# A change to a kernel

A Trainium2 kernel in raw Bass. Each change is traced through the code before it is run; then its result is given, and at the end why.

## The inputs

The reference program's inputs, by name, type and shape:

~~~text
L0_attn_x: float32 [4, 1024, 128]
L0_attn_norm_w: float32 [128]
L0_attn_in_proj_w: float32 [512, 128]
L0_attn_conv_w: float32 [256, 4]
L0_attn_conv_b: float32 [256]
L0_attn_x_proj_w: float32 [48, 256]
L0_attn_dt_proj_w: float32 [256, 16]
L0_attn_dt_proj_b: float32 [256]
L0_attn_A_log: float32 [256, 16]
L0_attn_D: float32 [256]
L0_attn_out_proj_w: float32 [128, 256]
L0_attn_norm_f_w: float32 [128]
L0_ffn_W1: float32 [8, 128, 512]
L0_ffn_b1: float32 [8, 512]
L0_ffn_W2: float32 [8, 512, 128]
L0_ffn_b2: float32 [8, 128]
L0_ffn_gate_W: float32 [128, 8]
L0_ffn_shared_W: float32 [128, 128]
L0_ffn_shared_b: float32 [128]
L0_ffn_gamma: float32 [128]
L0_ffn_beta: float32 [128]
L1_attn_Wq: float32 [16, 128, 8]
L1_attn_bq: float32 [16, 8]
L1_attn_Wk: float32 [16, 128, 8]
L1_attn_bk: float32 [16, 8]
L1_attn_Wv: float32 [16, 128, 8]
L1_attn_bv: float32 [16, 8]
L1_attn_Wo: float32 [128, 128]
L1_attn_bo: float32 [128]
L1_ffn_router_w: float32 [128, 64]
L1_ffn_w1: float32 [64, 128, 128]
L1_ffn_w2: float32 [64, 64, 128]
~~~

## The kernel

This version passes the check below. Parts that the changes do not touch are left out, as marked.

~~~python
from contextlib import ExitStack
import numpy as np
import concourse.bass as bass
from concourse import mybir
F32 = mybir.dt.float32
F32R = mybir.dt.float32r
BF16 = mybir.dt.bfloat16
I32 = mybir.dt.int32
U32 = mybir.dt.uint32
ALU = mybir.AluOpType
ACT = mybir.ActivationFunctionType
AX = mybir.AxisListType
P = 128
# ... lines 14 to 16 left out
CH = 512
NCH = T // CH
EPS = 1e-5
LN_EXP = "natural_log_exp_and_others"
# ... lines 21 to 41 left out
        for lo in range(0, rows.shape[0], step):
# ... lines 43 to 45 left out
def mamba_front(nc, io, keep):
    XN, U, DT, G, XT = keep["XN"], keep["U"], keep["DT"], keep["G"], keep["XT"]
    with ExitStack() as ctx:
        sb = lambda n, s, d=F32: ctx.enter_context(nc.sbuf_tensor("a_" + n, s, d))
        sem = lambda n: ctx.enter_context(nc.semaphore(n))
        bank = lambda n: ctx.enter_context(nc.psum_tensor(n, [P, CH], F32))
# ... lines 52 to 56 left out
        L = sb("L", [P, 2, 2, CH])
# ... lines 58 to 69 left out
        eps, one, ident, selw = keep["eps"], keep["one"], keep["ident"], keep["selw"]
# ... lines 71 to 74 left out
        s_w = sem("a_weights")
# ... lines 76 to 98 left out
        s_l = sem("a_ln_dt")
# ... lines 100 to 220 left out
        def _(dve):
# ... lines 222 to 228 left out
            def conv(b, h):
# ... lines 230 to 232 left out
                for k in range(TAPS):
                    for c in range(2):
# ... lines 235 to 238 left out
                        else:
                            dve.wait_ge(s_tap, i * (2 * TAPS - 2) + 2 * (k - 1) + c + 1)
                            ins = nc.vector.scalar_tensor_tensor(out=out, in0=src, scalar=conv_w[:, c, k:k + 1],
# ... lines 242 to 321 left out
def mamba_scan(nc, io, keep):
# ... lines 323 to 327 left out
    with ExitStack() as ctx:
        sb = lambda n, s, d=F32: ctx.enter_context(nc.sbuf_tensor("s_" + n, s, d))
        sem = lambda n: ctx.enter_context(nc.semaphore(n))
        bank = lambda n: ctx.enter_context(nc.psum_tensor(n, [P, CH], F32))
        sel = sb("sel", [P, 2 * NST, P], F32R)
        ident, selw = keep["ident"], keep["selw"]
# ... lines 334 to 347 left out
        ps_y = [bank(f"ps_y{c}") for c in range(2)]
        s_w = sem("s_weights")
# ... lines 350 to 365 left out
        s_m, s_mc, s_mi = sem("s_b_spread_early"), sem("s_b_copied"), sem("s_input_by_pool")
# ... lines 367 to 554 left out
def mamba_back(nc, io, keep):
    XN, U, XT, X1 = keep["XN"], keep["U"], keep["XT"], keep["X1"]
    ones, ident, eps = keep["ones"], keep["ident"], keep["eps"]
    with ExitStack() as ctx:
        sb = lambda n, s, d=F32: ctx.enter_context(nc.sbuf_tensor("k_" + n, s, d))
        def sem(n):
            keep["used_too"].append(ctx.enter_context(nc.semaphore("k_" + n)))
            return keep["used_too"][-1]
        banks = lambda n: [ctx.enter_context(nc.psum_tensor(f"k_{n}{k}", [P, CH], F32)) for k in range(2)]
        z_w, out_w, norm_w = keep["back_w"]
        s_w = keep["s_kw"]
# ... lines 566 to 573 left out
        s_z, s_sz, s_g, s_ce, s_o, s_t, s_sq, s_m = (sem(n) for n in (
# ... lines 575 to 679 left out
        sb = lambda n, s, d=F32: ctx.enter_context(nc.sbuf_tensor("m_" + n, s, d))
# ... lines 681 to 687 left out
NT = T // P
PER = CH // P
E0 = 8
HID = 512
HM = HID // P
BIG = 1e30
GROUPS = ((0, 8), (8, 24), (24, 32))
NGR = len(GROUPS)
GBLK = [2 * (hi - lo) + E0 - 1 for lo, hi in GROUPS]
KMAX = max(hi - lo for lo, hi in GROUPS)
QUADS = [(g, j, min(PER, GBLK[g] - j)) for g in range(NGR) for j in range(0, GBLK[g], PER)]
NQ = len(QUADS)
FIRSTB = [sum(n for _, _, n in QUADS[:q]) for q in range(NQ + 1)]
NBLK = FIRSTB[NQ]
QOF = [q for q in range(NQ) for _ in range(QUADS[q][2])]
GQ = [[q for q in range(NQ) if QUADS[q][0] == g] for g in range(NGR)]
GOF = [next(g for g, (lo, hi) in enumerate(GROUPS) if lo <= t < hi) for t in range(NT)]
# ... lines 705 to 711 stand in the diff
    return ap.unsqueeze(2).broadcast_to([ap.shape[0], ap.shape[1], n])
def row_wide(ap, n):
    return ap.unsqueeze(1).broadcast_to([ap.shape[0], n, ap.shape[1]])
def turns(q, ring):
    return q // ring + 1
def projection_weights(keep):
    flat = keep["over"][:].rearrange("p t e -> p (t e)")
    return [flat[:, j * P:(j + 1) * P] for j in range(3)], flat[:, 3 * P:3 * P + 2], flat[:, 4 * P:5 * P]
def ffn(nc, io, keep):
    X1, X2, X2t, ident = keep["X1"], keep["X2"], keep["X2t"], keep["ident"]
    xs, s_xz = keep["xs"], keep["s_xz"]
    ys = [nc.dram_tensor(f"expert_rows_out{g}", [GBLK[g] * P, P], F32).ap() for g in range(NGR)]
    with ExitStack() as ctx:
        sb = lambda n, s, d=F32: ctx.enter_context(nc.sbuf_tensor("f_" + n, s, d))
        def sem(n):
            keep["used_too"].append(ctx.enter_context(nc.semaphore("f_" + n)))
            return keep["used_too"][-1]
        bank = lambda n: ctx.enter_context(nc.psum_tensor("f_" + n, [P, CH], F32))
        ACC = X2t
        X1t = sb("X1t", [P, NT, P])
        gate_w = sb("gate_w", [P, E0])
        sh_w = sb("sh_w", [P, P])
        sh_b = sb("sh_b", [P, P])
        b2big = sb("b2big", [P, NT // 2, P])
        gamma = sb("gamma", [P, P])
        beta = sb("beta", [P, P])
        L = sb("L", [P, NT, E0])
# ... lines 739 to 745 stand in the diff
        comb = sb("comb", [P, NT, E0])
        combT = sb("combT", [P, 2, P])
# ... lines 748 to 766 stand in the diff
        ended = sb("ended", [1, NBLK, E0])
        eidf = sb("eidf", [1, NBLK])
        eid = sb("eid", [1, NBLK], I32)
# ... lines 770 to 774 left out
        HT = sb("HT", [P, RH, HM, P])
        YB = sb("YB", [P, RY, PER, P])
        YG = sb("YG", [P, RG, 2, P])
        stats = sb("stats", [P, NT, 6])
# ... lines 779 to 784 stand in the diff
        s_w, s_b2, s_z, s_k, s_lg, s_sh, s_tr = (sem(n) for n in (
            "weights", "b2_loaded", "b2_zeroed", "constants", "logits", "shared", "x_turned"))
        s_l, s_gelu, s_x1t, s_rt, s_d, s_exp, s_m, s_rk = (sem(n) for n in (
            "logits_copied", "shared_gelu", "x_token_major", "route", "difference", "gate_exp", "mask", "ranks"))
        s_ix, s_ei, s_cb, s_ct, s_ctc, s_b2m, s_shb, s_a0 = (sem(n) for n in (
            "slots", "block_experts", "comb", "comb_t", "comb_t_copied", "b2_sum", "shared_bias", "acc_begun"))
        s_sc = keep["s_dispatched"]
        s_xl = [sem(f"rows_loaded{r}") for r in range(RXS)]
        s_ew = [sem(f"expert_weights{r}") for r in range(RW)]
        s_ys = [sem(f"rows_stored{r}") for r in range(RY)]
        s_g = keep["s_gathered"]
        s_xt, s_xc, s_h, s_ht, s_y, s_yc = (sem(n) for n in (
            "rows_turned", "rows_copied", "hidden", "hidden_gelu", "expert_out", "out_copied"))
        s_add, s_ln, s_v, s_sq, s_fin, s_x2, s_x2c = (sem(n) for n in (
            "rows_added", "norm", "variance", "root", "x2_token_major", "x2_transposed", "x2_copied"))
# ... lines 800 to 805 stand in the diff
                (gate_w[:], io["gate_w"]), (sh_w[:], io["sh_w"]),
                (sh_b[:], io["sh_b"].rearrange("(a n) -> a n", a=1).broadcast_to([P, P])),
                (gamma[:], io["gamma"].rearrange("(a n) -> a n", a=1).broadcast_to([P, P])),
                (beta[:], io["beta"].rearrange("(a n) -> a n", a=1).broadcast_to([P, P])),
            ):
                sp.dma_start(dst, src).then_inc(s_w, 16)
# ... lines 812 to 814 left out
            for t in range(NT // 2):
                sp.dma_start(b2big[t * E0:(t + 1) * E0, t, :], io["b2"]).then_inc(s_b2, 16)
            def rows_in(q):
                g, j, n = QUADS[q]
                if j == 0:
                    sp.wait_ge(s_sc[g], 16 * 2 * (GROUPS[g][1] - GROUPS[g][0]))
                if q >= RXS:
                    sp.wait_ge(s_xt, q - RXS + 1)
                sp.dma_start(XS[:, q % RXS, 0:n, :], xs[g][j * P:(j + n) * P, :].rearrange("(a p) n -> p a n", p=P)).then_inc(s_xl[q % RXS], 16)
            def weights(k):
# ... lines 825 to 830 stand in the diff
            sp.wait_ge(s_ei, 1)
            for k in range(RW):
# ... lines 833 to 835 left out
            for q in range(NQ):
                for k in range(max(FIRSTB[q], RW), FIRSTB[q + 1]):
# ... lines 838 to 848 left out
        def _(pool):
            nc.gpsimd.iota(iota_i[:], pattern=[[0, NT], [1, E0]], base=0, channel_multiplier=0).then_inc(s_k, 1)
            nc.gpsimd.memset(trif[:], 0.0).then_inc(s_k, 1)
# ... lines 852 to 862 stand in the diff
            nc.gpsimd.memset(b2big[:], 0.0).then_inc(s_z, 1)
            pool.wait_ge(s_xz, filled(keep, s_xz))
# ... lines 865 to 871 stand in the diff
                                                in_=X1t[:, t, :], in_offset=None, bounds_check=GBLK[g] * P - 1,
                                                oob_is_err=False).then_inc(s_sc[g], 16)
            def gather(g):
                lo, hi = GROUPS[g]
                for r in range(RY):
                    done = [q for q in range(GQ[g][-1] + 1) if q % RY == r]
                    pool.wait_ge(s_ys[r], 16 * len(done))
                for t in range(lo, hi):
                    if t >= RG:
                        pool.wait_ge(s_add, 2 * PER * ((t - RG) // PER + 1))
                    for r in range(2):
                        pool.indirect_dma_start(out=YG[:, t % RG, r, :], out_offset=None, in_=ys[g],
                                                in_offset=bass.IndirectOffsetOnAxis(ap=idx_s[:, r, t:t + 1].bitcast(U32), axis=0),
                                                bounds_check=GBLK[g] * P - 1, oob_is_err=False).then_inc(s_g[t % RG], 16)
# ... lines 886 to 889 left out
            gather(1)
# ... lines 891 to 907 stand in the diff
                if k >= RH:
                    act.wait_ge(s_y, k - RH + 1)
                for m in range(HM):
                    nc.scalar.activation(HT[:, k % RH, m, :], ps_h[k % RH][:, m * P:(m + 1) * P], ACT.Gelu,
# ... lines 912 to 917 left out
            def root(g, nth):
                act.wait_ge(s_v, 2 * g + nth)
                part = rstd[:, GROUPS[g][0]:GROUPS[g][1]]
                nc.scalar.activation(part, part, ACT.Sqrt).then_inc(s_sq, 1)
# ... lines 922 to 932 left out
            for i in range(NCH):
                act.wait_ge(s_x2, i + 1)
                nc.scalar.activation(chunk(X2, i), ps_t[i % 2][:], ACT.Copy).then_inc(s_x2c, 1)
        @block.vector
        def _(dve):
            n = 0
            def link(ins):
                nonlocal n
                n += 1
                ins.then_inc(s_rt, 1)
                dve.wait_ge(s_rt, n)
            def also(ins):
# ... lines 945 to 1019 stand in the diff
                if q >= 2:
                    dve.wait_ge(s_h, FIRSTB[q - 1])
                cols = QUADS[q][2] * P
                nc.vector.tensor_copy(XT[:, q % 2, 0:cols], ps_t[q % 2][:, 0:cols]).then_inc(s_xc, 1)
            def out_copy(q):
                dve.wait_ge(s_y, FIRSTB[q + 1])
                if q >= RY:
                    dve.wait_ge(s_ys[q % RY], 16 * turns(q - RY, RY))
                cols = QUADS[q][2] * P
                nc.vector.tensor_copy(YB[:, q % RY].rearrange("p a n -> p (a n)")[:, 0:cols], ps_y[q % 2][:, 0:cols]).then_inc(s_yc, 1)
# ... lines 1030 to 1039 left out
            def variance(g, done):
                part = slice(*GROUPS[g])
                dve.wait_ge(s_ln, done)
                nc.vector.tensor_scalar(rstd[:, part], mv[:, part, 1], EPS, None, ALU.add).then_inc(s_v, 1)
            def inverse(g, nth):
                part = slice(*GROUPS[g])
                dve.wait_ge(s_sq, 2 * g + nth)
                dve.wait_ge(s_ln, mark(nc.vector.reciprocal(rstd[:, part], rstd[:, part])))
            def combine(i):
                tiles = range(i * PER, (i + 1) * PER)
                g = GOF[i * PER]
                part = slice(i * PER, (i + 1) * PER)
                dve.wait_ge(s_sc[g], 16 * 2 * (GROUPS[g][1] - GROUPS[g][0]))
# ... lines 1053 to 1068 left out
            def residual(g):
                tiles = range(*GROUPS[g])
# ... lines 1071 to 1083 left out
            def normalise(g):
                inverse(g, 2)
                for t in range(*GROUPS[g]):
                    nc.vector.tensor_scalar(ACC[:, t, :], ACC[:, t, :], mv[:, t, 0:1], rstd[:, t:t + 1],
                                            ALU.subtract, ALU.mult).then_inc(s_fin, 1)
            rows_copy(0)
# ... lines 1090 to 1095 stand in the diff
                    variance(0, combine(1))
                elif q == BESIDE + 2:
                    residual(0)
                elif q == BESIDE + 3:
                    normalise(0)
                elif q == NQ - 1:
# ... lines 1102 to 1110 left out
            normalise(2)
        @block.tensor
# ... lines 1113 to 1148 stand in the diff
                    pe.wait_ge(s_xc, q - 1)
                for a in range(QUADS[q][2]):
                    mm = nc.tensor.transpose(ps_t[q % 2][:, a * P:(a + 1) * P], XS[:, q % RXS, a, :], ident[:])
                mm.then_inc(s_xt, 1)
            def up(k):
                q = QOF[k]
# ... lines 1155 to 1157 left out
                if k >= RH:
                    pe.wait_ge(s_ht, HM * (k - RH + 1))
                for m in range(HM):
                    mm = nc.tensor.matmul(ps_h[k % RH][:, m * P:(m + 1) * P], w1[:, k % RW, m * P:(m + 1) * P], XT[:, q % 2, a * P:(a + 1) * P],
                                          start=True, stop=True)
                mm.then_inc(s_h, 1)
            def down(k):
                q = QOF[k]
                a = k - FIRSTB[q]
# ... lines 1167 to 1173 stand in the diff
                for m in range(HM):
                    mm = nc.tensor.matmul(ps_y[q % 2][:, a * P:(a + 1) * P], HT[:, k % RH, m, :], w2_e[:, m * P:(m + 1) * P],
                                          start=m == 0, stop=m == HM - 1)
                mm.then_inc(s_y, 1)
            pe.wait_ge(s_ix, 1)
            turn(0)
            expert = {}
            pe.wait_ge(s_ei, 1)
# ... lines 1182 to 1187 stand in the diff
            up_and_turn(0)
            up_and_turn(1)
            for k in range(NBLK):
# ... lines 1191 to 1196 stand in the diff
                if i >= 2:
                    pe.wait_ge(s_x2c, i - 1)
                for t in range(PER):
                    mm = nc.tensor.transpose(ps_t[i % 2][:, t * P:(t + 1) * P], ACC[:, i * PER + t, :], ident[:])
# ... lines 1201 to 1221 left out
RP = 4
# ... lines 1223 to 1225 left out
TOPK = 4
CAP = P
SLOTS = E1 * CAP
# ... lines 1229 to 1239 left out
def attn_project(nc, io, keep, dram):
    X2, Vt, Q, K = keep["X2"], keep["Vt"], keep["Q"], keep["K"]
    with ExitStack() as ctx:
        sb = lambda n, s, d=F32: ctx.enter_context(nc.sbuf_tensor("p_" + n, s, d))
        sem = lambda n: ctx.enter_context(nc.semaphore("p_" + n))
        bank = lambda n: ctx.enter_context(nc.psum_tensor("p_" + n, [P, CH], F32))
# ... lines 1246 to 1252 left out
        s_w = keep["s_pw"]
# ... lines 1254 to 1339 left out
GE = 4
NGE = E1 // GE
QTR = NT // BATCH
BEYOND = 1 << 17
IDS, PRB, DST = P, P + TOPK, P + 2 * TOPK
ROW = P + 3 * TOPK
# ... lines 1346 to 1393 left out
def attend_and_route(nc, io, keep, dram, slots):
    Vt, CX, ident, Q, K, s_ld = keep["Vt"], keep["CX"], keep["ident"], keep["Q"], keep["K"], keep["s_ld"]
    X, XM, ex, oh, w2 = keep["X2t"], keep["XM"], keep["over"], keep["oh"], keep["w2"]
    with ExitStack() as ctx:
        sb = lambda n, s, d=F32: ctx.enter_context(nc.sbuf_tensor("t_" + n, s, d))
        sem = lambda n: ctx.enter_context(nc.semaphore("t_" + n))
        bank = lambda n, m=1: ctx.enter_context(nc.psum_tensor("t_" + n, [P, m * CH], F32))
        VG = sb("VG", [P, 2, QT, GH * VW])
        PT = sb("PT", [P, RP, GH, CH])
# ... lines 1403 to 1420 left out
        top = sb("top", [P, QTR, 8])
        idx = sb("idx", [P, QTR, 8], U32)
# ... lines 1423 to 1425 left out
        iota = sb("iota", [P, QTR, E1])
# ... lines 1427 to 1431 left out
        M = sb("M", [P, QTR, E1], BF16)
        tri = sb("tri", [P, P], BF16)
        ones = sb("ones", [P, P], BF16)
        base = sb("base", [P, QTR + 1, E1])
        pos = sb("pos", [P, QTR, E1])
        posj = sb("posj", [P, TOPK, QTR])
        slot = sb("slot", [P, TOPK, QTR])
        past_cap = sb("past_cap", [P, TOPK, QTR])
        idx_s = sb("idx_s", [P, TOPK, NT], I32)
# ... lines 1441 to 1443 left out
        s_m, s_mb = sem("mask_f32"), sem("mask")
# ... lines 1445 to 1447 left out
        s_st, s_exp, s_mk, s_pv, s_vg = (sem(n) for n in ("scores2", "exped", "masked", "context", "v_group"))
        s_ev = sem("context_copied")
        s_dr, s_mq = sem("reciprocal"), sem("max_chain")
        s_zb = keep["s_zb"]
        s_w, s_zw, s_c0, s_bo = (sem(n) for n in ("route_weights", "w2_zeroed", "consts", "bias_added"))
        s_r, s_ln, s_v, s_sq, s_n = (sem(n) for n in ("residual", "norm", "variance", "sqrt", "normed"))
        s_rt, s_if, s_nt, s_e, s_pr, s_rm, s_x, s_sc = (sem(n) for n in (
# ... lines 1455 to 1581 left out
            def turned(q, k):
                for p in range(2):
                    act.wait_ge(s_st, turn_use(q, k) + p + 1)
                    if k:
                        act.wait_ge(s_p1, route_use(q, "out", p) + 1)
                    elif q:
                        act.wait_ge(s_p1, route_use(q - 1, "logits") + 1)
                    nc.scalar.activation(CXT[:, p, :], ps_s[p][:, 0:CH], ACT.Copy).then_inc(s_exp, 1)
# ... lines 1590 to 1625 left out
        def _(dve):
# ... lines 1627 to 1654 left out
            def divide(gi, c, use):
# ... lines 1656 to 1664 left out
                for t in range(PER):
                    ins = nc.vector.tensor_tensor(out[:, t], src[:, t, :, 0:DK], den[:, c, t].unsqueeze(2).broadcast_to([P, GH, DK]), ALU.mult)
                ins.then_inc(s_mx, 1)
            m = l = 0
            def link(ins):
                nonlocal m
                m += 1
                ins.then_inc(s_rt, 1)
                dve.wait_ge(s_rt, m)
            def also(ins):
                nonlocal m
                m += 1
                ins.then_inc(s_rt, 1)
# ... lines 1678 to 1709 left out
            def choose(q, lo, hi):
                tiles = slice(q * QTR + lo, q * QTR + hi)
                dve.wait_ge(s_mx, route_use(q, "logits", lo // PER) + 1 + BANKS1)
                for t in range(lo, hi):
                    also(nc.vector.max(top[:, t, :], LG[:, t, :]))
                yield
                dve.wait_ge(s_rt, m)
                for t in range(lo, hi):
                    also(nc.vector.max_index(idx[:, t, :], top[:, t, :], LG[:, t, :]))
                    if t == PER - 1:
                        yield
                yield
                dve.wait_ge(s_rt, m)
                nc.vector.tensor_copy(idxf[:, lo:hi], idx[:, lo:hi]).then_inc(s_if, 1)
                nc.vector.tensor_tensor(ex[:, tiles, :], LG[:, lo:hi], wide(top[:, lo:hi, 0], E1), ALU.subtract).then_inc(s_e, 1)
                nc.vector.tensor_tensor(ex4[:, lo:hi], top[:, lo:hi, 0:TOPK], wide(top[:, lo:hi, 0], TOPK), ALU.subtract).then_inc(s_e, 1)
                dve.wait_ge(s_if, unit(q, lo) + 1)
                nc.vector.tensor_copy(XM[:, tiles, IDS:IDS + TOPK], idxf[:, lo:hi, 0:TOPK]).then_inc(s_nt, 1)
                yield
                dve.wait_ge(s_pl, TOPK * q)
                for j in range(TOPK):
                    nc.vector.tensor_tensor(oh[:, j, lo:hi], iota[:, lo:hi], wide(idxf[:, lo:hi, j], E1), ALU.is_equal).then_inc(s_oh, 1)
                    if j % 2:
                        yield
                if q + 1 < BATCH:
                    return
                dve.wait_ge(s_oh, TOPK * (unit(q, lo) + 1))
                if lo == 0:
                    dve.wait_ge(s_ov, q)
                for j in range(2):
                    also(nc.vector.tensor_tensor(pair[:, j, lo:hi], oh[:, 2 * j, lo:hi], oh[:, 2 * j + 1, lo:hi], ALU.add))
                yield
                dve.wait_ge(s_rt, m)
                nc.vector.tensor_tensor(M[:, lo:hi], pair[:, 0, lo:hi], pair[:, 1, lo:hi], ALU.add).then_inc(s_rm, 1)
            def counts(q, use, lo, hi):
# ... lines 1745 to 1747 left out
                for t in range(lo, hi):
                    ins = nc.vector.tensor_tensor(base[:, t + 1, :], base[:, t, :], ps_1[use % BANKS1][:, (t - lo) * E1:(t - lo + 1) * E1], ALU.add)
# ... lines 1750 to 1757 left out
            def place(q, lo, hi):
                tiles = slice(q * QTR + lo, q * QTR + hi)
                dve.wait_ge(s_mx, route_use(q, "rank", 2 * (lo // PER) + 1) + 1 + BANKS1)
                if q + 1 < BATCH:
                    for _ in range(7):
                        yield
                    dve.wait_ge(s_pl, TOPK * (q + 1))
                else:
                    for j in range(TOPK):
                        also(nc.vector.tensor_tensor(oh[:, j, lo:hi], oh[:, j, lo:hi], pos[:, lo:hi], ALU.mult))
                    dve.wait_ge(s_rt, m)
                link(nc.vector.tensor_reduce(posj[:, :, lo:hi], oh[:, :, lo:hi], AX.X, ALU.add))
                yield
                experts = idxf[:, lo:hi, 0:TOPK].rearrange("p t j -> p j t")
                sl, pc = slot[:, :, lo:hi], past_cap[:, :, lo:hi]
                link(nc.vector.tensor_scalar(sl, posj[:, :, lo:hi], float(CAP - 1), None, ALU.min))
                link(nc.vector.scalar_tensor_tensor(out=sl, in0=experts, scalar=float(CAP), in1=sl, op0=ALU.mult, op1=ALU.add))
                link(nc.vector.tensor_scalar(pc, posj[:, :, lo:hi], float(CAP), float(BEYOND), ALU.is_ge, ALU.mult))
                link(nc.vector.tensor_tensor(pc, pc, sl, ALU.add))
                nc.vector.tensor_copy(idx_s[:, :, tiles], pc).then_inc(s_x, 1)
                yield
                dve.wait_ge(s_pr, 2 * unit(q, lo) + 2)
                link(nc.vector.tensor_reduce(total[:, lo:hi], ex[:, tiles, :], AX.X, ALU.add))
                link(nc.vector.reciprocal(total[:, lo:hi], total[:, lo:hi]))
                nc.vector.tensor_tensor(XM[:, tiles, PRB:PRB + TOPK], ex4[:, lo:hi], wide(total[:, lo:hi], TOPK), ALU.mult).then_inc(s_nt, 1)
                yield
                link(nc.vector.tensor_tensor(ex[:, tiles, :], ex[:, tiles, :], wide(total[:, lo:hi], E1), ALU.mult))
                link(nc.vector.scalar_tensor_tensor(out=beyond[:, lo:hi], in0=pos[:, lo:hi], scalar=float(CAP), in1=M[:, lo:hi], op0=ALU.is_ge, op1=ALU.mult))
                yield
                nc.vector.tensor_tensor(ex[:, tiles, :], ex[:, tiles, :], beyond[:, lo:hi], ALU.mult).then_inc(s_ov, 1)
# ... lines 1788 to 1929 left out
            def logits(q, use, lo, hi):
                pe.wait_ge(s_exp, turn_use(q, 1) + (hi - 1) // PER + 1 + AHEAD)
                pe.wait_ge(s_mx, use + 1)
                for t in range(lo, hi):
                    mm = nc.tensor.matmul(ps_1[use % BANKS1][:, (t - lo) * E1:(t - lo + 1) * E1], CXT[:, t // PER, t % PER * P:(t % PER + 1) * P], router[:],
                                          start=True, stop=True)
                mm.then_inc(s_p1, 1)
# ... lines 1937 to 1997 left out
        sb = lambda n, s, d=F32: ctx.enter_context(nc.sbuf_tensor("c_" + n, s, d))
# ... lines 1999 to 2003 left out
    ident, w1, w2, over, overT = keep["ident"], keep["w1"], keep["w2"], keep["over"], keep["overT"]
    RX = 4
    with ExitStack() as ctx:
        sb = lambda n, s, d=F32: ctx.enter_context(nc.sbuf_tensor("e_" + n, s, d))
        sem = lambda n: ctx.enter_context(nc.semaphore("e_" + n))
        bank = lambda n: ctx.enter_context(nc.psum_tensor("e_" + n, [P, CH], F32))
        x = sb("x", [P, RX, GE, ROW])
        xT = sb("xT", [P, 2, CH])
        S = sb("S", [P, 2, GE, I1])
# ... lines 2013 to 2019 left out
        mine = sb("mine", [P, RX, GE, 2, TOPK])
# ... lines 2021 to 2023 left out
        ps_h = [bank(f"ps_h{k}") for k in range(2)]
        ps_t = [bank(f"ps_t{k}") for k in range(2)]
        ps_y = [bank(f"ps_y{k}") for k in range(2)]
# ... lines 2027 to 2031 left out
        s_id, s_q, s_nt, s_l, s_ot, s_oc = (sem(n) for n in (
            "ids", "note_chain", "noted", "last_row", "over_turned", "over_copied"))
# ... lines 2034 to 2193 left out
    X, XM, ident, overT = keep["X2t"], keep["XM"], keep["ident"], keep["overT"]
    NP = NT // PER
    with ExitStack() as ctx:
        sb = lambda n, s, d=F32: ctx.enter_context(nc.sbuf_tensor("y_" + n, s, d))
        sem = lambda n: ctx.enter_context(nc.semaphore("y_" + n))
# ... lines 2199 to 2268 left out
    slots = keep["slots"]
# ... lines 2270 to 2272 left out
        flat = lambda lo, hi: QK[:, lo:hi].rearrange("p a j t -> p (a j t)").bitcast(F32)
# ... lines 2274 to 2284 left out
        sb = lambda n, s, d=F32: ctx.enter_context(nc.sbuf_tensor(n, s, d))
# ... lines 2286 to 2294 left out
        keep["slots"] = nc.dram_tensor("slots", [SLOTS, ROW], F32).ap()
# ... lines 2296 to 2314 left out
        gate_w=gated("gate_W"), sh_w=gated("shared_W"), sh_b=gated("shared_b"), gamma=gated("gamma"), beta=gated("beta"),
# ... lines 2316 to 2330 left out
~~~

## The check

Each version is built for the chip and then run in the instruction-level simulator with its race detector on. The run must end, and the outputs must be finite and agree with the reference within bounds. A version can fail by a data race, a semaphore race, a deadlock, NaN or inf, wrong values, a read of memory that it has not written, or a refusal by the build. The simulator fills memory that was never written with NaN and refuses most reads of bytes that still belong to an earlier tile.

## Change 1, to the kernel above

~~~diff
--- before.py
+++ after.py
@@ -705,7 +705,8 @@
 RW = 6
 RXS = 3
 RY = 3
-RH = 4
+RH = 3
+PARTS_OF = ((0, 1), (1, NGR))
 RG = 16
 BESIDE = GQ[1][4]
 def wide(ap, n):
@@ -739,7 +740,6 @@
         iota_i = sb("iota_i", [P, NT, E0], I32)
         iota = sb("iota", [P, NT, E0])
         oh = sb("oh", [P, 2, NT, E0])
-        eq = sb("eq", [P, NT, E0])
         top = sb("top", [P, 2, NT])
         idx = sb("idx", [P, 2, NT])
         wt = sb("wt", [P, 3, NT])
@@ -748,19 +748,22 @@
         trif = sb("trif", [P, P])
         tri = sb("tri", [P, P], BF16)
         onesb = sb("onesb", [P, P], BF16)
-        M = sb("M", [P, E0 * NT], BF16)
-        reset = sb("reset", [P, E0, NT])
+        sizes = [GROUPS[hi - 1][1] - GROUPS[lo][0] for lo, hi in PARTS_OF]
+        by_part = lambda n, shape, d=F32: [sb(f"{n}{p}", shape(nt), d) for p, nt in enumerate(sizes)]
+        eq = by_part("eq", lambda nt: [P, nt, E0])
+        M = by_part("M", lambda nt: [P, E0 * nt], BF16)
+        reset = by_part("reset", lambda nt: [P, E0, nt])
         reset_e = sb("reset_e", [P, NGR, E0])
-        seen = sb("seen", [P, E0, NT])
-        pos = sb("pos", [P, E0, NT])
+        seen = by_part("seen", lambda nt: [P, E0, nt])
+        pos = by_part("pos", lambda nt: [P, E0, nt])
         steps_i = sb("steps_i", [P, KMAX], I32)
         steps = sb("steps", [P, KMAX])
         more = sb("more", [P, NGR, E0, KMAX])
         nblk = sb("nblk", [P, NGR * E0])
         ends = sb("ends", [P, NGR * E0])
         begins = sb("begins", [P, NGR * E0])
-        prod = sb("prod", [P, 2, NT, E0])
-        slot = sb("slot", [P, 2, NT])
+        prod = by_part("prod", lambda nt: [P, 2, nt, E0])
+        slot = by_part("slot", lambda nt: [P, 2, nt])
         idx_s = sb("idx_s", [P, 2, NT], I32)
         blk_i = sb("blk_i", [1, max(GBLK)], I32)
         blk = sb("blk", [1, max(GBLK)])
@@ -779,6 +782,7 @@
         mv = sb("mv", [P, NT, 2])
         rstd = sb("rstd", [P, NT])
         ps_h = [bank(f"ps_h{m}") for m in range(RH)]
+        ps_r = bank("ps_r")
         ps_y = [bank(f"ps_y{k}") for k in range(2)]
         ps_t = [bank(f"ps_t{k}") for k in range(2)]
         s_w2 = sem("w2_loaded")
@@ -800,6 +804,7 @@
         ctx.enter_context(nc.allow_non_contiguous_dma(reason="small per-feature vectors"))
         block = ctx.enter_context(nc.Block())
         view = lambda a: a[:].rearrange("p e t -> p t e")
+        part_of = lambda k: 0 if QUADS[QOF[k]][0] < PARTS_OF[0][1] else 1
         @block.sync
         def _(sp):
             for dst, src in (
@@ -825,6 +830,8 @@
                 if k >= RW:
                     sp.wait_ge(s_y, k - RW + 1)
                 r = k % RW
+                if k == FIRSTB[GQ[1][0]]:
+                    sp.wait_ge(s_ei, 2)
                 one_e = bass.ds(sp.value_load(eid[0:1, k:k + 1], min_val=0, max_val=E0 - 1), 1)
                 sp.dma_start(w1[:, r, :], io["W1"][one_e].rearrange("a p n -> p (a n)")).then_inc(s_ew[r], 16)
                 sp.dma_start(b1[:, r, :], io["b1T"][one_e].rearrange("a p m -> p (a m)")).then_inc(s_ew[r], 16)
@@ -852,11 +859,14 @@
             pool.wait_ge(s_k, 2)
             nc.gpsimd.affine_select(out=trif[:], in_=trif[:], compare_op=ALU.is_gt, fill=-1.0, base=0,
                                     pattern=[[1, P]], channel_multiplier=-1).then_inc(s_k, 1)
-            nc.gpsimd.memset(reset[:], 1.0).then_inc(s_k, 1)
+            for p in range(2):
+                nc.gpsimd.memset(reset[p][:], 1.0).then_inc(s_k, 1)
             nc.gpsimd.memset(reset_e[:], 1.0).then_inc(s_k, 1)
-            pool.wait_ge(s_k, 5)
-            for lo, hi in GROUPS:
-                nc.gpsimd.memset(reset[:, :, lo:lo + 1], 0.0).then_inc(s_k, 1)
+            pool.wait_ge(s_k, 6)
+            for p, (a, z) in enumerate(PARTS_OF):
+                for lo, hi in GROUPS[a:z]:
+                    lo -= GROUPS[a][0]
+                    nc.gpsimd.memset(reset[p][:, :, lo:lo + 1], 0.0).then_inc(s_k, 1)
             nc.gpsimd.memset(reset_e[:, :, 0:1], 0.0).then_inc(s_k, 1)
             nc.gpsimd.iota(steps_i[:], pattern=[[P, KMAX]], base=0, channel_multiplier=0).then_inc(s_k, 1)
             nc.gpsimd.iota(blk_i[:], pattern=[[1, max(GBLK)]], base=0, channel_multiplier=0).then_inc(s_k, 1)
@@ -865,7 +875,7 @@
             def scatter(g):
                 lo, hi = GROUPS[g]
                 pool.wait_ge(s_x1t, -(-hi // PER))
-                pool.wait_ge(s_ix, 1)
+                pool.wait_ge(s_ix, 1 if g < PARTS_OF[0][1] else 2)
                 for t in range(lo, hi):
                     for r in range(2):
                         pool.indirect_dma_start(out=xs[g], out_offset=bass.IndirectOffsetOnAxis(ap=idx_s[:, r, t:t + 1].bitcast(U32), axis=0),
@@ -891,17 +901,21 @@
             gather(2)
         @block.scalar
         def _(act):
-            nc.scalar.preload_act_table_set(LN_EXP)
-            for i in range(NCH):
+            nc.scalar.preload_act_table(ACT.Gelu)
+            def row_major(i):
                 act.wait_ge(s_tr, i + 1)
                 nc.scalar.activation(X1t[:, i * PER:(i + 1) * PER, :].rearrange("p t n -> p (t n)"), ps_t[i % 2][:], ACT.Copy).then_inc(s_x1t, 1)
+            for i in range(4):
+                row_major(i)
+            for i in range(NCH):
+                act.wait_ge(s_sh, i + 1)
+                nc.scalar.activation(ACC[:, i * PER:(i + 1) * PER, :].rearrange("p t n -> p (t n)"), ps_y[i % 2][:], ACT.Gelu).then_inc(s_gelu, 1)
+                if i + 4 < NCH:
+                    row_major(i + 4)
+            nc.scalar.preload_act_table_set(LN_EXP)
             act.wait_ge(s_d, 1)
             nc.scalar.activation(wt[:, 2, :], wt[:, 0, :], ACT.Exp).then_inc(s_exp, 1)
             nc.scalar.preload_act_table(ACT.Gelu)
-            for i in range(NCH):
-                act.wait_ge(s_shb, i + 1)
-                part = ACC[:, i * PER:(i + 1) * PER, :].rearrange("p t n -> p (t n)")
-                nc.scalar.activation(part, part, ACT.Gelu).then_inc(s_gelu, 1)
             def hidden(k):
                 act.wait_ge(s_h, k + 1)
                 act.wait_ge(s_ew[k % RW], 32 * turns(k, RW))
@@ -945,75 +959,88 @@
                 nonlocal n
                 n += 1
                 ins.then_inc(s_rt, 1)
-            dve.wait_ge(s_k, 8 + NGR)
+            dve.wait_ge(s_k, 9 + NGR)
             also(nc.vector.tensor_copy(iota[:], iota_i[:]))
             also(nc.vector.tensor_copy(tri[:], trif[:]))
             also(nc.vector.memset(onesb[:], 1.0))
             also(nc.vector.tensor_copy(steps[:], steps_i[:]))
             also(nc.vector.tensor_copy(blk[:], blk_i[:]))
-            dve.wait_ge(s_lg, 1)
-            nc.vector.tensor_copy(L[:].rearrange("p t e -> p (t e)"), ps_h[0][:, 0:NT * E0]).then_inc(s_l, 1)
-            dve.wait_ge(s_l, 1)
-            dve.wait_ge(s_rt, n)
-            for r in range(2):
-                link(nc.vector.tensor_reduce(top[:, r, :], L[:], AX.X, ALU.max))
-                link(nc.vector.tensor_tensor(eq[:], L[:], wide(top[:, r, :], E0), ALU.is_equal))
-                link(nc.vector.scalar_tensor_tensor(out=eq[:], in0=eq[:], scalar=-float(E0), in1=iota[:], op0=ALU.mult, op1=ALU.add))
-                link(nc.vector.tensor_reduce(idx[:, r, :], eq[:], AX.X, ALU.min))
-                link(nc.vector.tensor_scalar(idx[:, r, :], idx[:, r, :], float(E0), None, ALU.add))
-                link(nc.vector.tensor_tensor(oh[:, r], iota[:], wide(idx[:, r, :], E0), ALU.is_equal))
-                if r == 0:
-                    link(nc.vector.scalar_tensor_tensor(out=L[:], in0=oh[:, 0], scalar=-BIG, in1=L[:], op0=ALU.mult, op1=ALU.add))
-            nc.vector.tensor_tensor(M[:].rearrange("p (e t) -> p t e", t=NT), oh[:, 0], oh[:, 1], ALU.add).then_inc(s_m, 1)
+            flat = lambda a: a[:].rearrange("p e t -> p (e t)")
+            def choose(p):
+                lo, hi = GROUPS[PARTS_OF[p][0]][0], GROUPS[PARTS_OF[p][1] - 1][1]
+                tiles = slice(lo, hi)
+                dve.wait_ge(s_lg, p + 1)
+                nc.vector.tensor_copy(L[:, tiles, :].rearrange("p t e -> p (t e)"), ps_r[:, lo * E0:hi * E0]).then_inc(s_l, 1)
+                dve.wait_ge(s_l, p + 1)
+                dve.wait_ge(s_rt, n)
+                for r in range(2):
+                    link(nc.vector.tensor_reduce(top[:, r, tiles], L[:, tiles, :], AX.X, ALU.max))
+                    link(nc.vector.tensor_tensor(eq[p][:], L[:, tiles, :], wide(top[:, r, tiles], E0), ALU.is_equal))
+                    link(nc.vector.scalar_tensor_tensor(out=eq[p][:], in0=eq[p][:], scalar=-float(E0), in1=iota[:, tiles, :], op0=ALU.mult, op1=ALU.add))
+                    link(nc.vector.tensor_reduce(idx[:, r, tiles], eq[p][:], AX.X, ALU.min))
+                    link(nc.vector.tensor_scalar(idx[:, r, tiles], idx[:, r, tiles], float(E0), None, ALU.add))
+                    link(nc.vector.tensor_tensor(oh[:, r, tiles, :], iota[:, tiles, :], wide(idx[:, r, tiles], E0), ALU.is_equal))
+                    if r == 0:
+                        link(nc.vector.scalar_tensor_tensor(out=L[:, tiles, :], in0=oh[:, 0, tiles, :], scalar=-BIG, in1=L[:, tiles, :],
+                                                            op0=ALU.mult, op1=ALU.add))
+                nc.vector.tensor_tensor(M[p][:].rearrange("p (e t) -> p t e", t=hi - lo), oh[:, 0, tiles, :], oh[:, 1, tiles, :], ALU.add).then_inc(s_m, 1)
+            def place(p):
+                a, z = PARTS_OF[p]
+                first_tile, nt = GROUPS[a][0], sizes[p]
+                cols = E0 * nt
+                counts, below = ps_r[:, CH - 2 * cols:CH - cols], ps_r[:, CH - cols:CH]
+                mine = slice(a * E0, z * E0)
+                dve.wait_ge(s_rk, 2 * p + 2)
+                link(nc.vector.tensor_tensor_scan(flat(seen[p]), flat(reset[p]), counts, 0.0, ALU.mult, ALU.add))
+                also(nc.vector.tensor_tensor(flat(pos[p]), flat(seen[p]), below, ALU.add))
+                for g in range(a, z):
+                    also(nc.vector.tensor_tensor(more[:, g], wide(seen[p][:, :, GROUPS[g][1] - first_tile - 1], KMAX), row_wide(steps[:], E0), ALU.is_gt))
+                dve.wait_ge(s_rt, n)
+                link(nc.vector.tensor_reduce(nblk[:, mine], more[:, a:z].rearrange("p g e k -> p (g e) k"), AX.X, ALU.add))
+                link(nc.vector.tensor_tensor_scan(ends[:, mine], reset_e[:, a:z].rearrange("p g e -> p (g e)"), nblk[:, mine], 0.0, ALU.mult, ALU.add))
+                link(nc.vector.tensor_tensor(begins[:, mine], ends[:, mine], nblk[:, mine], ALU.subtract))
+                for g in range(a, z):
+                    lo, hi = (t - first_tile for t in GROUPS[g])
+                    also(nc.vector.scalar_tensor_tensor(out=pos[p][:, :, lo:hi], in0=wide(begins[:, g * E0:(g + 1) * E0], hi - lo), scalar=float(P),
+                                                        in1=pos[p][:, :, lo:hi], op0=ALU.mult, op1=ALU.add))
+                dve.wait_ge(s_rt, n)
+                tiles = slice(first_tile, first_tile + nt)
+                for r in range(2):
+                    also(nc.vector.tensor_tensor(prod[p][:, r], oh[:, r, tiles, :], view(pos[p]), ALU.mult))
+                dve.wait_ge(s_rt, n)
+                link(nc.vector.tensor_reduce(slot[p][:].rearrange("p r t -> p (r t)"), prod[p][:].rearrange("p r t e -> p (r t) e"), AX.X, ALU.add))
+                nc.vector.tensor_copy(idx_s[:, :, tiles], slot[p][:]).then_inc(s_ix, 1)
+                first = begin = sum(GBLK[:a])
+                for g in range(a, z):
+                    also(nc.vector.tensor_tensor(ended[:, first:first + GBLK[g], :], row_wide(ends[0:1, g * E0:(g + 1) * E0], GBLK[g]),
+                                                 wide(blk[:, 0:GBLK[g]], E0), ALU.is_le))
+                    first += GBLK[g]
+                dve.wait_ge(s_rt, n)
+                link(nc.vector.tensor_reduce(eidf[:, begin:first], ended[:, begin:first, :], AX.X, ALU.add))
+                nc.vector.tensor_scalar(eid[:, begin:first], eidf[:, begin:first], float(E0 - 1), None, ALU.min).then_inc(s_ei, 1)
+            choose(0)
+            place(0)
+            choose(1)
             nc.vector.tensor_tensor(wt[:, 0, :], top[:, 1, :], top[:, 0, :], ALU.subtract).then_inc(s_d, 1)
-            dve.wait_ge(s_rk, 2)
-            flat = lambda a: a[:].rearrange("p e t -> p (e t)")
-            link(nc.vector.tensor_tensor_scan(flat(seen), flat(reset), ps_h[2][:, 0:E0 * NT], 0.0, ALU.mult, ALU.add))
-            also(nc.vector.tensor_tensor(flat(pos), flat(seen), ps_h[1][:, 0:E0 * NT], ALU.add))
-            for g, (lo, hi) in enumerate(GROUPS):
-                also(nc.vector.tensor_tensor(more[:, g], wide(seen[:, :, hi - 1], KMAX), row_wide(steps[:], E0), ALU.is_gt))
-            dve.wait_ge(s_rt, n)
-            link(nc.vector.tensor_reduce(nblk[:], more[:].rearrange("p g e k -> p (g e) k"), AX.X, ALU.add))
-            link(nc.vector.tensor_tensor_scan(ends[:], reset_e[:].rearrange("p g e -> p (g e)"), nblk[:], 0.0, ALU.mult, ALU.add))
-            link(nc.vector.tensor_tensor(begins[:], ends[:], nblk[:], ALU.subtract))
-            for g, (lo, hi) in enumerate(GROUPS):
-                also(nc.vector.scalar_tensor_tensor(out=pos[:, :, lo:hi], in0=wide(begins[:, g * E0:(g + 1) * E0], hi - lo), scalar=float(P),
-                                                    in1=pos[:, :, lo:hi], op0=ALU.mult, op1=ALU.add))
-            dve.wait_ge(s_rt, n)
-            for r in range(2):
-                also(nc.vector.tensor_tensor(prod[:, r], oh[:, r], view(pos), ALU.mult))
-            dve.wait_ge(s_rt, n)
-            link(nc.vector.tensor_reduce(slot[:].rearrange("p r t -> p (r t)"), prod[:].rearrange("p r t e -> p (r t) e"), AX.X, ALU.add))
-            nc.vector.tensor_copy(idx_s[:], slot[:]).then_inc(s_ix, 1)
-            first = 0
-            for g in range(NGR):
-                also(nc.vector.tensor_tensor(ended[:, first:first + GBLK[g], :], row_wide(ends[0:1, g * E0:(g + 1) * E0], GBLK[g]),
-                                             wide(blk[:, 0:GBLK[g]], E0), ALU.is_le))
-                first += GBLK[g]
-            dve.wait_ge(s_rt, n)
-            link(nc.vector.tensor_reduce(eidf[:], ended[:], AX.X, ALU.add))
-            nc.vector.tensor_scalar(eid[:], eidf[:], float(E0 - 1), None, ALU.min).then_inc(s_ei, 1)
-            dve.wait_ge(s_exp, 1)
-            link(nc.vector.tensor_scalar(wt[:, 0, :], wt[:, 2, :], 1.0, None, ALU.add))
-            link(nc.vector.reciprocal(wt[:, 1, :], wt[:, 0, :]))
-            link(nc.vector.tensor_tensor(wt[:, 2, :], wt[:, 2, :], wt[:, 1, :], ALU.mult))
-            for r in range(2):
-                also(nc.vector.tensor_tensor(oh[:, r], oh[:, r], wide(wt[:, 1 + r, :], E0), ALU.mult))
-            dve.wait_ge(s_rt, n)
-            nc.vector.tensor_tensor(comb[:], oh[:, 0], oh[:, 1], ALU.add).then_inc(s_cb, 1)
-            dve.wait_ge(s_w, 16 * 5)
-            for i in range(NCH):
-                dve.wait_ge(s_sh, i + 1)
-                nc.vector.tensor_tensor(ACC[:, i * PER:(i + 1) * PER, :], ps_y[i % 2][:].rearrange("p (t n) -> p t n", n=P),
-                                        row_wide(sh_b[:], PER), ALU.add).then_inc(s_shb, 1)
-            for h in range(2):
-                dve.wait_ge(s_ct, h + 1)
-                nc.vector.tensor_copy(combT[:, h, :], ps_t[h][:, 0:P]).then_inc(s_ctc, 1)
-            for i in range(NCH):
+            place(1)
+            def shares():
+                dve.wait_ge(s_exp, 1)
+                link(nc.vector.tensor_scalar(wt[:, 0, :], wt[:, 2, :], 1.0, None, ALU.add))
+                link(nc.vector.reciprocal(wt[:, 1, :], wt[:, 0, :]))
+                link(nc.vector.tensor_tensor(wt[:, 2, :], wt[:, 2, :], wt[:, 1, :], ALU.mult))
+                for r in range(2):
+                    also(nc.vector.tensor_tensor(oh[:, r], oh[:, r], wide(wt[:, 1 + r, :], E0), ALU.mult))
+                dve.wait_ge(s_rt, n)
+                nc.vector.tensor_tensor(comb[:], oh[:, 0], oh[:, 1], ALU.add).then_inc(s_cb, 1)
+            def turned_shares():
+                for h in range(2):
+                    dve.wait_ge(s_ct, h + 1)
+                    nc.vector.tensor_copy(combT[:, h, :], ps_r[:, h * P:(h + 1) * P]).then_inc(s_ctc, 1)
+            def biases(i):
                 dve.wait_ge(s_b2m, i + 1)
                 dve.wait_ge(s_gelu, i + 1)
                 part = ACC[:, i * PER:(i + 1) * PER, :].rearrange("p t n -> p (t n)")
-                nc.vector.scalar_tensor_tensor(out=part, in0=part, scalar=0.5, in1=ps_y[i % 2][:], op0=ALU.mult, op1=ALU.add).then_inc(s_a0, 1)
+                nc.vector.scalar_tensor_tensor(out=part, in0=part, scalar=0.5, in1=ps_r[:], op0=ALU.mult, op1=ALU.add).then_inc(s_a0, 1)
             m = 0
             def rows_copy(q):
                 dve.wait_ge(s_xt, q + 1)
@@ -1090,6 +1117,13 @@
             for q in range(NQ):
                 if q + 1 < NQ:
                     rows_copy(q + 1)
+                if q == 0:
+                    shares()
+                elif q == 1:
+                    turned_shares()
+                elif q < 2 + NCH // 2:
+                    biases(2 * q - 4)
+                    biases(2 * q - 3)
                 if q == BESIDE:
                     combine(0)
                 elif q == BESIDE + 1:
@@ -1113,36 +1147,52 @@
         def _(pe):
             pe.wait_ge(s_w, 16 * 5)
             tile = lambda t: X1[:, t * P:(t + 1) * P]
-            for t in range(NT):
-                mm = nc.tensor.matmul(ps_h[0][:, t * E0:(t + 1) * E0], tile(t), gate_w[:], start=True, stop=True)
-            mm.then_inc(s_lg, 1)
-            for i in range(NCH):
+            def logits(lo, hi):
+                for t in range(lo, hi):
+                    mm = nc.tensor.matmul(ps_r[:, t * E0:(t + 1) * E0], tile(t), gate_w[:], start=True, stop=True)
+                mm.then_inc(s_lg, 1)
+            def turned(i):
                 if i >= 2:
                     pe.wait_ge(s_x1t, i - 1)
                 for t in range(PER):
                     mm = nc.tensor.transpose(ps_t[i % 2][:, t * P:(t + 1) * P], tile(i * PER + t), ident[:])
                 mm.then_inc(s_tr, 1)
-            pe.wait_ge(s_m, 1)
-            nc.tensor.matmul(ps_h[2][:, 0:E0 * NT], onesb[:], M[:], start=True, stop=True).then_inc(s_rk, 1)
-            nc.tensor.matmul(ps_h[1][:, 0:E0 * NT], tri[:], M[:], start=True, stop=True).then_inc(s_rk, 1)
+            def shared(i):
+                if i >= 2:
+                    pe.wait_ge(s_gelu, i - 1)
+                for t in range(PER):
+                    out = ps_y[i % 2][:, t * P:(t + 1) * P]
+                    nc.tensor.matmul(out, tile(i * PER + t), sh_w[:], start=True, stop=False)
+                    mm = nc.tensor.matmul(out, ident[:], sh_b[:], start=False, stop=True)
+                mm.then_inc(s_sh, 1)
+            def ranks(p):
+                cols = E0 * sizes[p]
+                pe.wait_ge(s_m, p + 1)
+                nc.tensor.matmul(ps_r[:, CH - 2 * cols:CH - cols], onesb[:], M[p][:], start=True, stop=True).then_inc(s_rk, 1)
+                nc.tensor.matmul(ps_r[:, CH - cols:CH], tri[:], M[p][:], start=True, stop=True).then_inc(s_rk, 1)
+            logits(0, sizes[0])
+            logits(sizes[0], NT)
+            for i in range(2):
+                turned(i)
+            ranks(0)
+            for i in range(2, 4):
+                turned(i)
             for i in range(NCH):
-                if i >= 2:
-                    pe.wait_ge(s_shb, i - 1)
-                for t in range(PER):
-                    mm = nc.tensor.matmul(ps_y[i % 2][:, t * P:(t + 1) * P], tile(i * PER + t), sh_w[:], start=True, stop=True)
-                mm.then_inc(s_sh, 1)
-            pe.wait_ge(s_cb, 1)
-            pe.wait_ge(s_x1t, NCH)
-            for h in range(2):
-                nc.tensor.transpose(ps_t[h][:, 0:P], comb[:, h * 16:(h + 1) * 16, :].rearrange("p t e -> p (t e)"), ident[:]).then_inc(s_ct, 1)
-            pe.wait_ge(s_b2, 16 * NT // 2)
-            pe.wait_ge(s_ctc, 2)
-            for i in range(NCH):
-                pe.wait_ge(s_shb, min(i + 7, NCH))
-                if i >= 2:
-                    pe.wait_ge(s_a0, i - 1)
+                shared(i)
+                if i + 4 < NCH:
+                    turned(i + 4)
+            ranks(1)
+            def comb_turned():
+                pe.wait_ge(s_cb, 1)
+                for h in range(2):
+                    nc.tensor.transpose(ps_r[:, h * P:(h + 1) * P], comb[:, h * 16:(h + 1) * 16, :].rearrange("p t e -> p (t e)"), ident[:]).then_inc(s_ct, 1)
+            def b2_sum(i):
+                pe.wait_ge(s_b2, 16 * NT // 2)
+                pe.wait_ge(s_ctc, 2)
+                if i:
+                    pe.wait_ge(s_a0, i)
                 cols = b2big[:, (i % 4) * PER:(i % 4 + 1) * PER, :].rearrange("p t n -> p (t n)")
-                nc.tensor.matmul(ps_y[i % 2][:], combT[:, i // 4, :], cols, start=True, stop=True).then_inc(s_b2m, 1)
+                nc.tensor.matmul(ps_r[:], combT[:, i // 4, :], cols, start=True, stop=True).then_inc(s_b2m, 1)
             def turn(q):
                 pe.wait_ge(s_xl[q % RXS], 16 * turns(q, RXS))
                 if q >= 2:
@@ -1167,7 +1217,7 @@
                 pe.wait_ge(s_ht, HM * (k + 1))
                 if a == 0:
                     if q < 2:
-                        pe.wait_ge(s_a0, NCH)
+                        pe.wait_ge(s_gelu, NCH)
                     else:
                         pe.wait_ge(s_yc, q - 1)
                 w2_e = w2[:, bass.ds(expert[k], 1), :].rearrange("p a n -> p (a n)")
@@ -1182,6 +1232,8 @@
             pe.wait_ge(s_w2, 16 * E0)
             def up_and_turn(k):
                 up(k)
+                if k == FIRSTB[GQ[1][0]]:
+                    pe.wait_ge(s_ei, 2)
                 expert[k] = pe.value_load(eid[0:1, k:k + 1], min_val=0, max_val=E0 - 1)
                 if k == FIRSTB[QOF[k]] and QOF[k] + 1 < NQ:
                     turn(QOF[k] + 1)
@@ -1191,6 +1243,11 @@
                 if k + 2 < NBLK:
                     up_and_turn(k + 2)
                 down(k)
+                q, nth = QOF[k], k - FIRSTB[QOF[k]]
+                if q == 1 and nth == 0:
+                    comb_turned()
+                elif 2 <= q < 2 + NCH // 2 and nth < 2:
+                    b2_sum(2 * q - 4 + nth)
             pe.wait_ge(s_xc, NQ)
             for i in range(NCH):
                 pe.wait_ge(s_fin, (i + 1) * PER)
~~~

### Trace

1. The hunks in order.
- Constants: `RH` goes 4 to 3, and `PARTS_OF = ((0, 1), (1, NGR))` is added.
- SBUF: `eq`, `M`, `reset`, `seen`, `pos`, `prod` and `slot` become per-part lists.
- PSUM: `ps_r` is added.
- sp: `weights` gets a wait for `s_ei` 2.
- Pool: two `reset` memsets, shifted zero columns, and a per-group `s_ix` wait in `scatter`.
- ACT: `row_major` is interleaved with Gelu read straight from `ps_y`; Exp moves later.
- DVE: `choose`/`place` per part; `shares`, `turned_shares` and `biases` move into the q loop.
- PE: logits, ranks, comb transposes and b2 sums all go to `ps_r`; the shared bias goes through `ident`; `down` waits on `s_gelu`; `up_and_turn` waits for `s_ei` 2.

2. Shapes. `GROUPS` ends at 32, so NT = 32, PER = 4, NCH = 8. GBLK = 23, 39, 23; NBLK = 85; the quads number 6 + 10 + 6 = 22. `sizes` = [8, 24]. `FIRSTB[GQ[1][0]]` = FIRSTB[6] = 23, the first block of group 1. `place(0)` writes `eid` 0..22 and `place(1)` writes 23..84. Both readers wait for `s_ei` 2 at k = 23, so no unwritten expert id is read.

3. Space. Banks: ps_h 3, ps_r 1, ps_y 2, ps_t 2, which is 8 in all and fills PSUM exactly. The split SBUF tensors sum to their old sizes (8 + 24 = 32 tiles), so growth is at most padding.

4. Constant count. Pool: iota 1, trif 2, select 3, two resets 5, `reset_e` 6, matching `pool.wait_ge(s_k, 6)`. Then three columns, `reset_e` zero and two iotas give 12. `9 + NGR` = 12. Part 1 zero columns are 8-8 = 0 and 24-8 = 16, which are right.

5. Columns of `ps_r`, 512 wide. Logits part 0 take 0:64 and part 1 takes 64:256. ranks(0): cols 64, counts 384:448, below 448:512. ranks(1): cols 192, counts 128:320, below 320:512. Could ranks(1) overwrite unread data? It waits for `s_m` 2, which DVE raises after copying part 1 logits (`dve.wait_ge(s_l, p + 1)`) and after `place(0)`, whose scan and add were waited on through `s_rt`. By bytes that is ordered.

6. Is the same bank also ordered? PE issues `logits(0, sizes[0])`, whose last matmul raises `s_lg` to 1, and next `logits(sizes[0], NT)`, 24 more matmuls into `ps_r[:, 64:256]`, with no wait between. DVE in `choose(0)` does `dve.wait_ge(s_lg, p + 1)` with value 1 and then `tensor_copy(L[:, tiles, :]..., ps_r[:, lo * E0:hi * E0])`, reading `ps_r[:, 0:64]`. Both cover 128 partitions. Nothing makes the copy wait for matmul 31, and nothing makes matmul 8 wait for `s_l`. The columns differ, but the bank and all four quadrants are the same. The Trainium skill's PSUM page says a TensorE write and a VectorE read in one bank and quadrant collide even on disjoint columns, with an error and wrong read data. The replaced code raised `s_lg` only after all 32 tiles.

7. Could something else delay the copy? DVE first waits for `s_k` 12 and does five small ops. These come from Pool, unrelated to PE progress, so they order nothing. The suspicion stands.

8. A second site: `comb_turned` writes `ps_r[:, 0:128]` with `s_ct` 1, then `ps_r[:, 128:256]` with `s_ct` 2. `turned_shares` waits only for `h + 1`, so at h = 0 DVE reads columns 0:128 while PE may write 128:256. Before, the halves lay in `ps_t[0]` and `ps_t[1]`, different banks. This is the same hazard again.

9. Other `ps_r` uses. `b2_sum(0)` waits for `s_ctc` 2; `b2_sum(i)` waits for `s_a0` i; `biases(i)` waits for `s_b2m` i+1. They alternate fully. ranks(0) waits for `s_m` 1, past the first copy; choose(1) reads only after place(0) waited for `s_rk` 2, so PE is finished there. `place(1)` waits for `s_rk` 4, both matmuls.

10. Does the start-up deadlock? PE turned(0), turned(1), ranks(0), then turned(2) needs `s_x1t` 1 and turned(3) needs 2. ACT does rows 0..3, then Gelu 0, row 4, Gelu 1, row 5. shared(2) needs `s_gelu` 1; turned(6) needs `s_x1t` 5, from row 4 after Gelu 0. Last trip: shared(7) needs `s_gelu` 6. All are reachable.

11. The removed `pe.wait_ge(s_x1t, NCH)`: does `turn(0)` overwrite ps_t[0] before row 6 is read? shared(7) waits for Gelu(5), which ACT issues after rows 6 and 7. The PSUM page calls the ScalarE queue strict FIFO, so those reads precede it. ps_y for q < 2 waits `s_gelu` 8.

12. Accumulation in `shared`: per t, start=True then start=False on the same columns, one group open at a time. `ident.T @ sh_b` adds the bias. The next start=True clears bits only after the former group closed. Values hold.

13. Late loop. DVE q=0 produces `s_cb`; PE needs it after down(4). DVE q=2 biases(0) needs b2_sum(0) after down(8), and rows_copy(3) needs turn(3) at up(8), issued before down(6). The last, b2_sum(7), follows down(17) at q=5; combine(0) starts at q=10. No cycle appears in the printed lines. The removed DVE wait on `s_w` is covered through PE's wait and `s_lg`.

14. Weighing. Data flow, counts and waits otherwise close. What remains is `ps_r` shared by PE writes and a DVE read with no ordering, first at the logits and again at the comb transposes. The first is met earliest and should be reported as a PSUM bank conflict. The doubt is whether the detector counts disjoint columns and an unordered pair. Forecast: a data race.

Verdict before the run: it fails with a data race (chance of passing: 15 in 100).

### Result

The version failed with a data race.

~~~text
PsumBankConflict: PSUM bank conflict (core 0): DVE READ(f_ps_r) and the earlier PE WRITE(f_ps_r) both use PSUM bank 3, partitions 0-31, and nothing orders them: the earlier instruction is PE instruction #675 and engine DVE is only synchronized with PE instructions through #666.
Prior Instruction I-8077 :  PE Matmult out=[dt.float32@f_ps_r_set+128:[[512, 128], [1, 8]]] in=[dt.float32@f_gate_w_set:[[8, 128], [1, 8]], dt.float32@X1_set+2048:[[4480, 128], [1, 128]]] start_tensor_calc=True stop_tensor_calc=True tile_size=(128, 128) tile_position=(0, 0) 
Current Instruction I-7218 : DVE TensorCopy wait:S[f_logits]>=1 out=[dt.float32@f_L_set:[[256, 128], [1, 64]]] in=[dt.float32@f_ps_r_set:[[512, 128], [1, 64]]]  update:S[f_logits_copied]++1
~~~

## Trying a fix

Step 6 found it: the PE write at `f_ps_r_set+128` is tile 16's logits, instruction #675, nine after #666, tile 7's, where `s_lg` became 1; I-7218 is `choose(0)`'s copy. PE must wait for that copy. Step 8's transposes need both counts too.

~~~diff
--- before.py
+++ after.py
@@ -1035,5 +1035,5 @@
             def turned_shares():
                 for h in range(2):
-                    dve.wait_ge(s_ct, h + 1)
+                    dve.wait_ge(s_ct, 2)
                     nc.vector.tensor_copy(combT[:, h, :], ps_r[:, h * P:(h + 1) * P]).then_inc(s_ctc, 1)
             def biases(i):
@@ -1172,4 +1172,5 @@
                 nc.tensor.matmul(ps_r[:, CH - cols:CH], tri[:], M[p][:], start=True, stop=True).then_inc(s_rk, 1)
             logits(0, sizes[0])
+            pe.wait_ge(s_l, 1)
             logits(sizes[0], NT)
             for i in range(2):
~~~

The first copy raises `s_l` before PE writes tile 8, and both comb transposes finish before either half is read. The copy needs only `s_lg` 1 and the constants, and `comb_turned` has no wait between its transposes, so neither wait closes a cycle. No count or space changes. The remaining risk is a fault the early stop hid, such as an ordering in left-out lines of the expert loop. Chance of passing: 84 in 100.

The patched version passed the check.

The pass confirms that the two waits close both conflicts on `ps_r` without a deadlock; the patched version was not run on a chip. No run tested the `s_ct` wait alone. The patch cures the fault and keeps the change, giving up overlaps: PE's logits from tile 8 on, and `turned(0)` and `turned(1)` behind them, beside the first copy, and the second comb transpose beside the first half's copy. In the printed lines `s_shb` is now unused.

## Why change 1 failed

The rule is in the Trainium skill's PSUM page: PE and DVE accesses to one bank and quadrant must be ordered, whatever the columns. Before the change, one signal after all the logits supplied that order, and a separate bank for each comb half made it unnecessary between the halves. If the accesses overlap on a chip, the page measures a `PSUM_COLLISION` error, status 1004, and mostly wrong data for colliding reads. This kernel on a chip: not run.

The trace in hindsight. Steps 6 and 8 decided it, and step 7 rightly found that the `s_k` wait orders nothing against PE.

One step is false. Step 13 says "b2_sum(7), follows down(17) at q=5". `FIRSTB[5]` is 20 and `nth` is 1, so it follows down(21); block 17 lies in q = 4. It still precedes combine(0) at q = 10, so the conclusion stands.

The result settles step 14's doubt: the checker does count disjoint columns. Step 8's fault is real in the code but is not the reported pair, and no run reported it; the patched version removes it with the wait for 2. The pass of the patched version supports steps 10 and 13 on the absence of a deadlock.

To carry over. When results that lay in separate PSUM banks, or were signalled once at the end, are moved into one bank, in the same quadrants, and signalled in parts, check that PE waits for the reader of the first part before it writes the next, or that the reader waits for the last write, even when the columns are disjoint.
